# A change to a kernel

A Trainium2 kernel in raw Bass. Each change is traced through the code before it is run; then its result is given, and at the end why.

## The inputs

From the reference program:

~~~python
kernel_name = 'mk_sandwich_d1_jaxref_r8_98fb61'
~~~

The reference program's inputs, by name, type and shape:

~~~text
L0_attn_x: float32 [1, 2048, 128]
L0_attn_W_hg: float32 [256, 128]
L0_attn_W_out: float32 [128, 128]
L0_ffn_wqkv: float32 [2, 128, 1536]
L0_ffn_q_scale: float32 [2, 64]
L0_ffn_k_scale: float32 [2, 64]
L0_ffn_wo: float32 [2, 512, 128]
L0_ffn_ln_g: float32 [2, 128]
L0_ffn_ln_b: float32 [2, 128]
L0_ffn_w1: float32 [2, 128, 682]
L0_ffn_b1: float32 [2, 682]
L0_ffn_w2: float32 [2, 341, 128]
L0_ffn_b2: float32 [2, 128]
~~~

## The kernel

This version passes the check below. Parts that the changes do not touch are left out, as marked.

~~~python
from contextlib import ExitStack
import numpy as np
import concourse.bass as bass
from concourse import mybir
F32 = mybir.dt.float32
F32R = mybir.dt.float32r
BF16 = mybir.dt.bfloat16
I32 = mybir.dt.int32
ALU = mybir.AluOpType
ACT = mybir.ActivationFunctionType
AX = mybir.AxisListType
P = 128
DIM = 128
N = 2048
HEADS, DH, WINDOW = 8, 64, 64
INNER = HEADS * DH
PAIRS = HEADS // 2
HID = int(DIM * 4 * 2 / 3)
DEPTH = 2
TILES = N // P
GT = 4
GROUPS = TILES // GT
GTOK = GT * P
LAST = DEPTH * GROUPS
CHUNKS = [(0, 128), (128, 128), (256, HID - 256)]
TAIL = HID - 256
TABW = 4 * DH
MASKED = -1.0e30
LN_EPS = 1e-5
NORM_FLOOR = 1e-24
RSQRT_SEED = 0x5F3759DF
CHAIN = {0: 5, 1: 6}
# ... lines 33 to 39 left out
    scale = base[None, :] ** power[:, None]
# ... lines 41 to 52 left out
def sandwich_kernel(nc, x, w_hg_t, w_out_t, wqkv, wo, ln_g, ln_b, w1, b1, w2, b2,
                    tables, head_scales, consts, out):
    ctx = ExitStack()
    with ctx:
        def sb(name, shape, dt=F32):
            return ctx.enter_context(nc.sbuf_tensor(name, shape, dt))
        def sem(name):
            return ctx.enter_context(nc.semaphore(name))
        group_in = nc.dram_tensor("group_in", (LAST, 1 + GTOK, DIM), F32, kind="Internal").ap()
        def tiles_of(ap):
            return ap.rearrange("(k p) d -> p k d", p=P)
        def group_tiles(ap, g):
            return ap[:, GT * g:GT * g + GT, :] if isinstance(g, int) else ap[:, bass.ds(GT * g, GT), :]
# ... lines 66 to 68 left out
        ident = const[:, 0:P]
# ... lines 70 to 81 left out
        wo_sb = [sb(f"wo_sb{l}", [P, 4, DIM]) for l in range(DEPTH)]
        w2_sb = [sb(f"w2_sb{l}", [P, 3, DIM]) for l in range(DEPTH)]
        lngb = [sb(f"lngb{l}", [P, 2]) for l in range(DEPTH)]
        b1_sb = [sb(f"b1_sb{l}", [P, 6]) for l in range(DEPTH)]
        head_scale = sb("head_scale", [P, TABW])
        x_in = sb("x_in", [P, TILES, DIM])
        normed = sb("normed", [P, TILES, DIM])
# ... lines 89 to 97 left out
        x_res = sb("x_res", [P, GT, DIM])
# ... lines 99 to 118 left out
        probs_t = sb("probs_t", [P, HEADS, P])
        o_tok = sb("o_tok", [P, INNER])
        o_t = sb("o_t", [P, 4, P])
        x_attn = sb("x_attn", [P, GT + 1, DIM])
        x_early = sb("x_early", [P, 2, DIM])
        h2 = sb("h2", [P, GT, DIM])
        h2_t = sb("h2_t", [P, GTOK])
        h2_hi, h2_lo = sb("h2_hi", [P, GTOK], F32R), sb("h2_lo", [P, GTOK], F32R)
        gelu_g = sb("gelu_g", [P, 3, GTOK])
        gated = sb("gated", [P, 3, GTOK])
        y = sb("y", [P, GT, DIM])
        y_out = sb("y_out", [P, GT, DIM])
# ... lines 131 to 133 left out
        bank = [ctx.enter_context(nc.psum_tensor(f"bank{i}", [P, 512], F32)) for i in range(4)]
        upper = ctx.enter_context(nc.psum_tensor("upper", [P, 4, 512], F32))
# ... lines 136 to 140 left out
        misc_bank = bank[7]
        pt_bank = s_bank
        o_bank = bank[2]
        up_bank = [(bank[3], bank[4]), (bank[0], bank[1]), (bank[7], bank[2])]
        ht_bank, h2t_bank = bank[3], bank[4]
# ... lines 146 to 159 left out
        early_moved = sem("early_moved")
# ... lines 161 to 171 left out
        h2_var, h2_floored, h2_dev = sem("h2_var"), sem("h2_floored"), sem("h2_dev")
        y_var, y_floored, y_dev = sem("y_var"), sem("y_floored"), sem("y_dev")
        qt_done, kt_done, q_saved, k_saved, v_saved = sem("qt_done"), sem("kt_done"), sem("q_saved"), sem("k_saved"), sem("v_saved")
        s_done, max_ready, exp_done = sem("s_done"), sem("max_ready"), sem("exp_done")
        pt_done, pt_saved0, pt_saved1 = sem("pt_done"), sem("pt_saved0"), sem("pt_saved1")
        pv_done, o_ready, ot_done, ot_saved = sem("pv_done"), sem("o_ready"), sem("ot_done"), sem("ot_saved")
        wo_done, xa_ready = sem("wo_done"), sem("xa_ready")
        h2_in, carry_in, h2_ready = sem("h2_in"), sem("carry_in"), sem("h2_ready")
        h2t_done, h2t_saved, h2_split = sem("h2t_done"), sem("h2t_saved"), sem("h2_split")
        up_done, gelu_done, gated_done = sem("up_done"), sem("gelu_done"), sem("gated_done")
        down_done, y_read, y_ready = sem("down_done"), sem("y_read"), sem("y_ready")
        out_ready, stored = sem("out_ready"), sem("stored")
        FIRST_LAYER = 32 * GROUPS
        y_normed = sem("y_normed")
# ... lines 186 to 188 left out
        def need(eng, s, value):
            if isinstance(value, int) and value <= 0:
                return
            eng.wait_ge(s, value)
            if eng.engine == mybir.EngineType.SP and not isinstance(value, int):
                settle(eng)
# ... lines 195 to 204 left out
                    self.first = self.t % TILES == 0
                else:
                    self.valid, self.layer, self.first = True, layer, False
        def passes(eng, body, steps=None):
            body(-1, 0)
            body(0, 0)
            for layer in range(DEPTH):
                G0, G1 = GROUPS * layer + 1, GROUPS * (layer + 1) - 1
                if steps:
                    steps.enter()
                with eng.Fori(G0, G1) as G:
                    if steps:
                        steps.at(G - G0, CHAIN[layer])
                    body(G, layer)
                if steps:
                    steps.leave(G1 - G0)
                body(G1, layer)
                body(G1 + 1, layer)
        class Steps:
            def __init__(self, eng, s):
                self.eng, self.sem, self.base, self.n = eng, s, 0, 0
            def mark(self, ins):
# ... lines 227 to 243 left out
        PIECES = 5
        @block.sync
        def _(sp):
# ... lines 247 to 282 left out
            def load_residual(G, j):
                need(sp, xa_ready, GT * (G - 1) + j + 1)
                sp.dma_start(x_res[:, j, :], group_in[G, 1 + j * P:1 + (j + 1) * P, :]).then_inc(res_in[j], 16)
            def load_h2(F):
                need(sp, xa_ready, GT * F + GT)
                need(sp, early_moved, F + 1)
                sp.dma_start(h2[0:1, :, 64:128], x_attn[P - 1:P, 0:GT, 64:128]).then_inc(h2_in, 16)
                sp.dma_start(h2[:, :, 0:64], x_attn[:, 1:GT + 1, 0:64]).then_inc(h2_in, 16)
                sp.dma_start(h2[1:113, :, 64:128], x_attn[0:112, 1:GT + 1, 64:128]).then_inc(h2_in, 16)
                sp.dma_start(h2[113:128, :, 64:128], x_attn[112:127, 1:GT + 1, 64:128]).then_inc(h2_in, 16)
            def load_carry(F):
                need(sp, h2_in, 64 * (F + 1))
                ends = isinstance(F, int) and F % GROUPS == GROUPS - 1
                last = zeros[P - 1:P, 64:128] if ends else x_attn[P - 1:P, GT, 64:128]
                sp.dma_start(x_attn[P - 1:P, 0, 64:128], last).then_inc(carry_in, 16)
            def store(F, layer):
                if layer == 0:
                    need(sp, y_ready, F + 1)
                    sp.dma_start(tiles_of(group_in[F + GROUPS, 1:1 + GTOK, :]), y[:, :, :]).then_inc(stored, 16)
                    if not (isinstance(F, int) and F == GROUPS - 1):
                        sp.dma_start(group_in[F + GROUPS + 1, 0:1, :], y[P - 1:P, GT - 1, :]).then_inc(stored, 16)
                else:
                    need(sp, out_ready, F - GROUPS + 1)
                    sp.dma_start(by_group(out)[F - GROUPS], y_out[:, :, :]).then_inc(stored, 16)
                need(sp, carry_in, 16 * (F + 1))
            def store_mixed(g):
                sp.dma_start(tiles_of(group_in[g, 1:1 + GTOK, :]), group_tiles(normed, g)).then_inc(xf_stored, 16)
                if not (isinstance(g, int) and g == GROUPS - 1):
                    src = normed[P - 1:P, GT * g + GT - 1, :]
                    sp.dma_start(group_in[g + 1, 0:1, :], src).then_inc(xf_stored, 16)
# ... lines 313 to 322 left out
            sp.wait_ge(xf_ready, GROUPS)
            store_mixed(GROUPS - 1)
            sp.wait_ge(xf_stored, 16 * (2 * GROUPS - 1))
            def body(G, layer):
                number = isinstance(G, int)
                for j in range(GT):
                    cur = At(G, j, 0, layer)
                    if j == 0 and not (number and not 0 <= G < LAST - 1):
                        load_tables(G + 1)
                        if layer == 0 or (number and G <= GROUPS):
                            need(sp, stored, 16 + 32 * (G - 1))
                        else:
                            sp.wait_ge(stored, FIRST_LAYER)
                        load_group(G + 1)
                    ffn = j == 0 and not (number and G < 1)
                    if ffn:
                        load_h2(G - 1)
                    if cur.valid and not (number and cur.t < GT):
                        load_residual(cur.group, cur.slot)
                    if cur.valid:
                        need(sp, pv_done, cur.t - 3)
                        need(sp, v_saved, cur.t + 1)
                        sp.dma_start(v_mid[cur.slot][0:64, :], v_tok[(cur.slot - 1) % GT][64:128, :]).then_inc(v_mid_in[cur.slot], 16)
                        sp.dma_start(v_mid[cur.slot][64:128, :], v_tok[cur.slot][0:64, :]).then_inc(v_mid_in[cur.slot], 16)
                    if ffn:
                        load_carry(G - 1)
                        if number and G == LAST:
                            store(LAST - 2, DEPTH - 1)
                if not (number and (G < 1 or G == LAST - 1)):
                    store(G - 1, (G - 1) // GROUPS if number else layer)
            passes(sp, body)
            sp.wait_ge(stored, FIRST_LAYER + 16 * GROUPS)
        @block.gpsimd
        def _(pool):
# ... lines 357 to 389 left out
            def deviation_roots(n, variance_in, floored_in, done):
                pool.wait_ge(variance_in, n)
                pool.tensor_tensor(floored[:, 2 * HEADS:], mean_var[:, 0:GT, 1], eps[:, :], ALU.add).then_inc(floored_in, 1)
                pool.wait_ge(floored_in, n)
                pool.tensor_tensor(rn[:, 2 * HEADS:], floored[:, 2 * HEADS:], minus_half[:, 0:GT], ALU.pow).then_inc(done, 1)
            pool.wait_ge(init_done, 5)
            def body(G, layer):
                number = isinstance(G, int)
                for j in range(GT):
                    cur = At(G, j, 0, layer)
                    t = cur.t
                    if cur.valid:
                        pool.wait_ge(q_rot, 2 * (t + 1))
                        pool.wait_ge(k_rot, 2 * (t + 1))
                        need(pool, kt_done, t - 1)
                        pool.tensor_tensor(rot[cur.par][:, :, 0:32], rot_cos[:, :, 0:32], rot_sin[:, :, 32:64], ALU.add).then_inc(rot_added, 1)
                        pool.tensor_tensor(rot[cur.par][:, :, 32:64], rot_cos[:, :, 32:64], rot_sin[:, :, 0:32], ALU.add).then_inc(rot_added, 1)
                    if not (number and not 0 <= G < LAST - 1):
                        scale_table(G + 1, j)
                    if cur.valid:
                        norm_roots(t)
                    if j == 1 and not (number and G < 1):
                        deviation_roots(G, h2_var, h2_floored, h2_dev)
                    if j == 3 and (G > GROUPS if number else layer == DEPTH - 1):
                        deviation_roots(G - GROUPS, y_var, y_floored, y_dev)
                    if cur.valid:
                        pool.wait_ge(rn_ready, t + 1)
                        pool.wait_ge(rot_added, 2 * (t + 1))
                        pool.tensor_tensor(rot[cur.par][:, :, :], rot[cur.par][:, :, :],
                                           rn[:, 0:2 * HEADS].unsqueeze(2).broadcast_to([P, 2 * HEADS, DH]),
                                           ALU.mult).then_inc(rot_scaled, 1)
                    if not number and layer == 0 and j == 2:
                        low_half(G)
                    if cur.valid and cur.slot == 0 and not (number and G < 0):
                        pool.wait_ge(k_saved, t)
                        pool.wait_ge(s_done, 2 * (t - GT + 1))
                        settle(pool)
                        if cur.first:
                            pool.memset(k_t[:, :, 0:WINDOW], 0.0).then_inc(k_carried, 1)
                        else:
                            pool.tensor_copy(k_t[:, :, 0:WINDOW], k_t[:, :, GTOK:GTOK + WINDOW]).then_inc(k_carried, 1)
                    if j == 3 and (G > GROUPS if number else layer == DEPTH - 1):
                        g = G - 1 - GROUPS
                        pool.wait_ge(y_normed, g + 1)
                        pool.tensor_tensor(y_out[:, :, :], y_out[:, :, :], group_tiles(x_in, g), ALU.add).then_inc(out_ready, 1)
            passes(pool, body)
        W_IN = 16 * DEPTH * 12
        @block.tensor
        def _(pe):
            def product3(out_ap, lhs, rhs, lhs_lo, rhs_lo, rhs_lo_ready=None):
                pe.matmul(out_ap, lhs, rhs, start=True, stop=False)
                pe.matmul(out_ap, lhs_lo, rhs, start=False, stop=False)
# ... lines 442 to 488 left out
                        h = half * HEADS + 2 * p
                        last = pe.transpose(b[:, p * P:(p + 1) * P], rot[a.par][:, h:h + 2, :].rearrange("p h d -> p (h d)"), ident)
                    last.then_inc(ready, 1)
            def transpose_o(a):
                pe.wait_ge(o_ready, a.t + 1)
                need(pe, xa_ready, a.t)
                for c in range(4):
                    last = pe.transpose(misc_bank[:, c * P:(c + 1) * P], o_tok[:, c * P:(c + 1) * P], ident)
                last.then_inc(ot_done, 1)
            def project_qkv(a):
                pe.wait_ge(ht_hi, a.group + 1)
                pe.wait_ge(ht_lo, a.group + 1)
                need(pe, q_rot, 2 * a.t)
                need(pe, k_rot, 2 * a.t)
# ... lines 503 to 511 left out
            def transpose_probs(a, half):
                pe.wait_ge(exp_done, 2 * a.t + 1 + half)
                for h in range(4 * half, 4 * half + 4):
                    last = pe.transpose(pt_bank[half][:, (h % 4) * P:(h % 4 + 1) * P], probs[:, h, :], ident)
                last.then_inc(pt_done, 1)
            def project_out(a):
                pe.wait_ge(ot_saved, a.t + 1)
                for c in range(4):
                    last = pe.matmul(misc_bank[:, 0:DIM], o_t[:, c, :], wo_sb[a.layer][:, c, :],
                                     start=(c == 0), stop=(c == 3))
                last.then_inc(wo_done, 1)
            def scores(a):
                if a.slot == 0:
# ... lines 525 to 557 left out
            def transpose_h2(F):
                pe.wait_ge(h2_ready, F + 1)
                for k in range(GT):
                    last = pe.transpose(h2t_bank[:, k * P:(k + 1) * P], h2[:, k, :], ident)
                last.then_inc(h2t_done, 1)
            def feed_forward(F, layer, t_now):
                taken = min(t_now, DEPTH * TILES) if isinstance(F, int) else t_now
                pe.wait_ge(h2t_saved, 2 * F + 1)
                for c, (c0, cn) in enumerate(CHUNKS):
                    if c == 1:
                        pe.wait_ge(q_rot, 2 * taken)
                        pe.wait_ge(k_rot, 2 * taken)
                        pe.wait_ge(squared, 2 * taken)
                    if c == 2:
                        pe.wait_ge(ot_saved, min(t_now - 3, DEPTH * TILES) if isinstance(F, int) else t_now - 3)
                        pe.wait_ge(xa_ready, min(t_now - 4, DEPTH * TILES) if isinstance(F, int) else t_now - 4)
                        pe.wait_ge(o_ready, min(t_now - 2, DEPTH * TILES) if isinstance(F, int) else t_now - 2)
                    cols = [slice(part * HID + c0, part * HID + c0 + cn) for part in range(2)]
                    for part, (b, w) in enumerate(zip(up_bank[c], cols)):
                        if c == 0 and part == 1:
                            pe.wait_ge(h2t_saved, 2 * F + 2)
                            settle(pe)
                        pe.matmul(b[0:cn, :], w1_hi[layer][:, w], h2_hi[:, :], start=True, stop=False)
                        pe.matmul(b[0:cn, :], w1_lo[layer][:, w], h2_hi[:, :], start=False, stop=False)
                    if c == 0:
                        pe.wait_ge(h2_split, F + 1)
                        settle(pe)
                    for b, w in zip(up_bank[c], cols):
                        last = pe.matmul(b[0:cn, :], w1_hi[layer][:, w], h2_lo[:, :], start=False, stop=True)
                    last.then_inc(up_done, 1)
                for c, (c0, cn) in enumerate(CHUNKS):
                    pe.wait_ge(gated_done, 3 * F + c + 1)
                    for k in range(GT):
                        rows = cn + 1 if c == 2 else cn
                        last = pe.matmul(y_bank[:, k * P:(k + 1) * P], gated[0:rows, c, k * P:(k + 1) * P],
                                         w2_sb[layer][0:rows, c, :], start=(c == 0 and k == 0), stop=(c == 2),
                                         skip_group_check=True)
                last.then_inc(down_done, 1)
            pe.wait_ge(init_done, 5)
            pe.wait_ge(const_bf, 3)
            pe.wait_ge(w_ffn_in, W_IN)
            pe.wait_ge(low_split, PIECES)
            transpose_inputs(0)
            def body(G, layer):
                number = isinstance(G, int)
                if number and G == GROUPS - 1:
                    pe.wait_ge(w_high, 2 * DEPTH)
                    pe.wait_ge(w_split, 4)
                for j in range(GT):
                    cur, prev, mid, done, after = (At(G, j, back, layer) for back in range(5))
                    ffn = j == 2 and not (number and G < 1)
                    if cur.valid:
                        project_qkv(cur)
                    if after.valid:
                        project_out(after)
                    if mid.valid:
                        transpose_probs(mid, 0)
                        transpose_probs(mid, 1)
                    if prev.valid:
                        if j == 3:
                            pe.wait_ge(y_read, G + 1)
                        transpose_qk(prev)
                    if done.valid:
                        transpose_o(done)
                    if mid.valid:
                        mix_values(mid)
                    if prev.valid:
                        pe.wait_ge(q_saved, prev.t + 1)
                        pe.wait_ge(k_saved, prev.t + 1)
                    if j == 0 and not (number and not 0 <= G < LAST - 1):
                        transpose_inputs(G + 1)
                    if ffn:
                        transpose_h2(G - 1)
                    if prev.valid:
                        scores(prev)
                    if ffn:
                        feed_forward(G - 1, (G - 1) // GROUPS if number else layer, cur.t + 1 if not number
                                     else min(cur.t + 1, DEPTH * TILES + 4))
            passes(pe, body)
        @block.scalar
        def _(act):
            act.wait_ge(w_mix_in, 32)
# ... lines 640 to 684 left out
            def exponentials(a, half):
                act.wait_ge(max_ready, 2 * a.t + 1 + half)
                if half == 0:
                    need(act, pt_done, 2 * a.t)
                    need(act, o_ready, a.t - 1)
                for h in range(4 * half, 4 * half + 4):
                    last = act.activation(probs[:, h, :], s_bank[half][:, (h % 4) * P:(h % 4 + 1) * P], ACT.Exp,
                                          bias=neg_max[a.par][:, h:h + 1], accum_out=row_sum[a.par][:, h:h + 1])
                last.then_inc(exp_done, 1)
            def body(G, layer):
                number = isinstance(G, int)
                for j in range(GT):
                    cur, prev, mid, done = (At(G, j, back, layer) for back in range(4))
                    if mid.valid:
                        exponentials(mid, 0)
                        exponentials(mid, 1)
                    if cur.valid:
                        act.wait_ge(v_done, cur.t + 1)
                        need(act, pv_done, cur.t - 3)
                        if not (number and cur.t < GT):
                            moved = At(G, j, 3, layer)
                            act.wait_ge(v_mid_in[moved.slot], 32 * (moved.group + 1))
                        act.copy(v_tok[cur.slot][:, :], v_bank[:, :]).then_inc(v_saved, 1)
                        need(act, ss_ready, cur.t)
                        for n, (b, read) in enumerate(((q_bank, q_rot), (k_bank, k_rot))):
                            act.wait_ge(read, 2 * (cur.t + 1))
                            act.activation(sq[:, n * INNER:(n + 1) * INNER], b[:, :], ACT.Square).then_inc(squared, 1)
                    if mid.valid:
                        act.wait_ge(pt_done, 2 * mid.t + 1)
                        need(act, pv_done, mid.t)
                        act.copy(probs_t[:, 0:4, :], pt_bank[0][:, :].rearrange("p (h t) -> p h t", h=4)).then_inc(pt_saved0, 1)
                    if prev.valid:
                        act.wait_ge(qt_done, prev.t + 1)
                        need(act, s_done, 2 * prev.t)
                        act.copy(q_t[:, :, :], qt_bank[:, :].rearrange("p (c t) -> p c t", c=PAIRS)).then_inc(q_saved, 1)
                        act.wait_ge(kt_done, prev.t + 1)
                        if prev.slot == GT - 1:
                            act.wait_ge(k_carried, prev.group + 1)
                        act.copy(k_t[:, :, WINDOW + prev.slot * P:WINDOW + (prev.slot + 1) * P],
                                 kt_bank[:, :].rearrange("p (c t) -> p c t", c=PAIRS)).then_inc(k_saved, 1)
                    if done.valid:
                        act.wait_ge(ot_done, done.t + 1)
                        need(act, wo_done, done.t)
                        act.copy(o_t[:, :, :], misc_bank[:, :].rearrange("p (c t) -> p c t", c=4)).then_inc(ot_saved, 1)
                    if j == 0 and not (number and not 0 <= G < LAST - 1):
                        save_inputs(G + 1)
                    if j == 2 and not (number and G < 1):
                        F = G - 1
                        l = F // GROUPS if number else layer
                        act.wait_ge(h2t_done, F + 1)
                        for dst in (h2_hi, h2_t):
                            act.activation(dst[:, :], h2t_bank[:, :], ACT.Identity, bias=lngb[l][:, 1:2],
                                           scale=lngb[l][:, 0:1]).then_inc(h2t_saved, 1)
                        for c, (c0, cn) in enumerate(CHUNKS):
                            act.wait_ge(up_done, 3 * F + c + 1)
                            act.activation(gelu_g[0:cn, c, :], up_bank[c][1][0:cn, :], ACT.Gelu,
                                           bias=b1_sb[l][0:cn, 3 + c:4 + c]).then_inc(gelu_done, 1)
            passes(act, body)
        @block.vector
        def _(dve):
            steps = Steps(dve, dve_chain)
# ... lines 746 to 878 left out
            def variances(src, done):
                settle(dve)
                for k in range(GT):
                    last = dve.bn_stats(stats[:, k, :], src[:, k, :])
                link(last)
                settle(dve)
                for k in range(GT):
                    last = dve.bn_aggr(mean_var[:, k, :], stats[:, k, :])
                last.then_inc(done, 1)
            def normalise_tiles(dst, src, ready, n):
                dve.wait_ge(ready, n)
                for k in range(GT):
                    col = 2 * HEADS + k
                    last = dve.tensor_scalar(dst[:, k, :], src[:, k, :], mean_var[:, k, 0:1], rn[:, col:col + 1],
                                             ALU.subtract, ALU.mult)
                return last
            def save_probs(a):
                dve.wait_ge(pt_done, 2 * a.t + 2)
                need(dve, pv_done, a.t)
                dve.tensor_copy(probs_t[:, 4:8, :], pt_bank[1][:, :].rearrange("p (h t) -> p h t", h=4)).then_inc(pt_saved1, 1)
            def add_residual(a):
                dve.wait_ge(wo_done, a.t + 1)
                if isinstance(a.t, int) and a.t < GT:
                    dve.wait_ge(x_res_first, 16)
                else:
                    dve.wait_ge(res_in[a.slot], 16 * a.group)
                dst = x_early[:, a.slot, :] if a.slot < 2 else x_attn[:, a.slot + 1, :]
                dve.tensor_tensor(dst, misc_bank[:, 0:DIM], x_res[:, a.slot, :], ALU.add).then_inc(xa_ready, 1)
            def row_max(a, half):
                dve.wait_ge(s_done, 2 * a.t + 1 + half)
                need(dve, exp_done, 2 * (a.t - 1))
                src = s_bank[half][:, :].rearrange("p (h k) -> p h k", h=4)
                dve.tensor_reduce(neg_max[a.par][:, 4 * half:4 * half + 4], src, AX.X, ALU.max, negate=True).then_inc(max_ready, 1)
            def invert_sums(a):
                dve.wait_ge(exp_done, 2 * a.t + 2)
                steps.mark(dve.reciprocal(inv_sum[:, :], row_sum[a.par][:, :]))
            def divide_o(a):
                steps.catch_up()
                dve.wait_ge(pv_done, a.t + 1)
                need(dve, ot_done, a.t)
                split = lambda ap: ap.rearrange("p (c f d) -> p f c d", f=2, d=DH)
                inverse = inv_sum[:, :].rearrange("p (f c) -> p f c", f=2).unsqueeze(3).broadcast_to([P, 2, PAIRS, DH])
                dve.tensor_tensor(split(o_tok[:, :]), split(o_bank[:, :]), inverse, ALU.mult).then_inc(o_ready, 1)
            def split_h2(F):
                dve.wait_ge(h2t_saved, 2 * (F + 1))
                dve.tensor_tensor(h2_lo[:, :], h2_t[:, :], h2_hi[:, :].bitcast(F32), ALU.subtract).then_inc(h2_split, 1)
            def gate(F, layer, c, cn):
                dve.wait_ge(gelu_done, 3 * F + c + 1)
                dve.scalar_tensor_tensor(gated[0:cn, c, :], up_bank[c][0][0:cn, :], b1_sb[layer][0:cn, c:c + 1],
                                         gelu_g[0:cn, c, :], ALU.add, ALU.mult).then_inc(gated_done, 1)
            def place_early(G):
                if not (isinstance(G, int) and G >= LAST):
                    dve.wait_ge(xa_ready, GT * G + 2)
                    dve.tensor_copy(x_attn[:, 1:3, :], x_early[:, :, :]).then_inc(early_moved, 1)
            def finish_group(F, layer):
                dve.wait_ge(down_done, F + 1)
                dve.wait_ge(stored, 16 + 32 * F if layer == 0 else FIRST_LAYER)
                add = dve.tensor_tensor(y[:, :, :], y_bank[:, :].rearrange("p (k d) -> p k d", k=GT),
                                        x_attn[:, 1:GT + 1, :], ALU.add)
                add.then_inc(y_read, 1)
                dve.wait_ge(y_read, F + 2)
                dve.wait_ge(carry_in, 16 * (F + 1))
                place_early(F + 1)
                if layer == 0:
                    dve.nop().then_inc(y_ready, 1)
            def body(G, layer):
                number = isinstance(G, int)
                for j in range(GT):
                    cur, prev, mid, done, after = (At(G, j, back, layer) for back in range(5))
                    norm, ffn = (j == n and not (number and G < 1) for n in (1, 2))
                    final = j == 3 and (GROUPS < G != LAST - 1 if number else layer == DEPTH - 1)
                    if mid.valid and j != 3:
                        row_max(mid, 0)
                    if done.valid and j != 3:
                        invert_sums(done)
                    if done.valid and j != 3:
                        divide_o(done)
                    if mid.valid and j != 3:
                        row_max(mid, 1)
                    if cur.valid:
                        rotate(cur)
                    if after.valid:
                        add_residual(after)
                    if j == 0 and number and G == LAST:
                        variances(y, y_var)
                        dve.wait_ge(stored, FIRST_LAYER + 16 * (LAST - 2 - GROUPS))
                        normalise_tiles(y_out, y, y_dev, LAST - 1 - GROUPS).then_inc(y_normed, 1)
                    if mid.valid:
                        save_probs(mid)
                    if ffn:
                        normalise_tiles(h2, h2, h2_dev, G).then_inc(h2_ready, 1)
                    if cur.valid:
                        sum_squares(cur)
                    if norm:
                        dve.wait_ge(h2_in, 64 * G)
                        variances(h2, h2_var)
                    if final:
                        variances(y, y_var)
                        need(dve, stored, FIRST_LAYER + 16 * (G - 1 - GROUPS))
                        normalise_tiles(y_out, y, y_dev, G - GROUPS).then_inc(y_normed, 1)
                    if j == 0 and not (number and not 0 <= G < LAST - 1):
                        split_inputs(G + 1)
                    if ffn:
                        split_h2(G - 1)
                    if j == 2:
                        if mid.valid:
                            invert_sums(mid)
                            divide_o(mid)
                        for half in range(2):
                            if prev.valid:
                                row_max(prev, half)
                    if ffn:
                        l = (G - 1) // GROUPS if number else layer
                        for c, (c0, cn) in enumerate(CHUNKS):
                            gate(G - 1, l, c, cn)
                        finish_group(G - 1, l)
                    elif j == 2 and number and G == 0:
                        dve.nop().then_inc(y_read, 1)
                        place_early(0)
            passes(dve, body, steps)
def kernel(L0_attn_x, L0_attn_W_hg, L0_attn_W_out, L0_ffn_wqkv, L0_ffn_q_scale, L0_ffn_k_scale, L0_ffn_wo,
           L0_ffn_ln_g, L0_ffn_ln_b, L0_ffn_w1, L0_ffn_b1, L0_ffn_w2, L0_ffn_b2):
    import concourse.bacc as bacc
    from concourse.bass_utils import run_bass_kernel_spmd
    tables = np.tile(rotary_tables().reshape(GROUPS, GT, P, TABW).transpose(0, 2, 1, 3), (DEPTH, 1, 1, 1))
# ... lines 1004 to 1015 left out
    args = [nc.dram_tensor(k, a.shape, mybir.dt.from_np(a.dtype), kind="ExternalInput").ap() for k, a in arrays.items()]
    out = nc.dram_tensor("out", (N, DIM), F32, kind="ExternalOutput").ap()
# ... lines 1018 to 1021 left out
~~~

## The check

Each version is built for the chip and then run in the instruction-level simulator with its race detector on. The run must end, and the outputs must be finite and agree with the reference within bounds. A version can fail by a data race, a semaphore race, a deadlock, NaN or inf, wrong values, a read of memory that it has not written, or a refusal by the build. The simulator fills memory that was never written with NaN and refuses most reads of bytes that still belong to an earlier tile. The race detector takes semaphore waits and drains, with what follows from them, as order. Queue order serves between TensorE's matmuls and transposes, except in the row-tile case below; on another engine it does not order a compute instruction's write after an earlier compute instruction's read, whatever the distance. It also counts as data races, when nothing orders them, two engines on one PSUM bank and 32-partition quadrant, reads included; two matmuls from different row tiles of one tiling mode into one bank and quadrant; and two Pool instructions in which different Q7 cores both read or both write the same 16 partitions, the cores being counted from each operand's start partition. A wait on an engine's compute instruction covers its earlier compute instructions. Most reads of SBUF or PSUM bytes last written under another tensor's name are refused, padding included.

## Change 1, to the kernel above

~~~diff
--- before.py
+++ after.py
@@ -120,6 +120,7 @@
         o_tok = sb("o_tok", [P, INNER])
         o_t = sb("o_t", [P, 4, P])
         x_attn = sb("x_attn", [P, GT + 1, DIM])
+        x_last = normed
         x_early = sb("x_early", [P, 2, DIM])
         h2 = sb("h2", [P, GT, DIM])
         h2_t = sb("h2_t", [P, GTOK])
@@ -205,7 +206,9 @@
                     self.first = self.t % TILES == 0
                 else:
                     self.valid, self.layer, self.first = True, layer, False
-        def passes(eng, body, steps=None):
+        def tile(t):
+            return At(t // GT, t % GT, 3, DEPTH - 1)
+        def passes(eng, body, ending, steps=None):
             body(-1, 0)
             body(0, 0)
             for layer in range(DEPTH):
@@ -218,8 +221,11 @@
                     body(G, layer)
                 if steps:
                     steps.leave(G1 - G0)
-                body(G1, layer)
-                body(G1 + 1, layer)
+                if layer < DEPTH - 1:
+                    body(G1, layer)
+                    body(G1 + 1, layer)
+            body(LAST - 1, DEPTH - 1, 2)
+            ending()
         class Steps:
             def __init__(self, eng, s):
                 self.eng, self.sem, self.base, self.n = eng, s, 0, 0
@@ -285,16 +291,23 @@
                 sp.dma_start(x_res[:, j, :], group_in[G, 1 + j * P:1 + (j + 1) * P, :]).then_inc(res_in[j], 16)
             def load_h2(F):
                 need(sp, xa_ready, GT * F + GT)
-                need(sp, early_moved, F + 1)
-                sp.dma_start(h2[0:1, :, 64:128], x_attn[P - 1:P, 0:GT, 64:128]).then_inc(h2_in, 16)
-                sp.dma_start(h2[:, :, 0:64], x_attn[:, 1:GT + 1, 0:64]).then_inc(h2_in, 16)
-                sp.dma_start(h2[1:113, :, 64:128], x_attn[0:112, 1:GT + 1, 64:128]).then_inc(h2_in, 16)
-                sp.dma_start(h2[113:128, :, 64:128], x_attn[112:127, 1:GT + 1, 64:128]).then_inc(h2_in, 16)
+                src = x_attn
+                if isinstance(F, int) and F == LAST - 1:
+                    need(sp, h2t_done, F)
+                    need(sp, carry_in, 16 * F)
+                    src = x_last
+                else:
+                    need(sp, early_moved, F + 1)
+                sp.dma_start(h2[0:1, :, 64:128], src[P - 1:P, 0:GT, 64:128]).then_inc(h2_in, 16)
+                sp.dma_start(h2[:, :, 0:64], src[:, 1:GT + 1, 0:64]).then_inc(h2_in, 16)
+                sp.dma_start(h2[1:113, :, 64:128], src[0:112, 1:GT + 1, 64:128]).then_inc(h2_in, 16)
+                sp.dma_start(h2[113:128, :, 64:128], src[112:127, 1:GT + 1, 64:128]).then_inc(h2_in, 16)
             def load_carry(F):
                 need(sp, h2_in, 64 * (F + 1))
                 ends = isinstance(F, int) and F % GROUPS == GROUPS - 1
                 last = zeros[P - 1:P, 64:128] if ends else x_attn[P - 1:P, GT, 64:128]
-                sp.dma_start(x_attn[P - 1:P, 0, 64:128], last).then_inc(carry_in, 16)
+                dst = x_last if isinstance(F, int) and F == LAST - 2 else x_attn
+                sp.dma_start(dst[P - 1:P, 0, 64:128], last).then_inc(carry_in, 16)
             def store(F, layer):
                 if layer == 0:
                     need(sp, y_ready, F + 1)
@@ -304,7 +317,8 @@
                 else:
                     need(sp, out_ready, F - GROUPS + 1)
                     sp.dma_start(by_group(out)[F - GROUPS], y_out[:, :, :]).then_inc(stored, 16)
-                need(sp, carry_in, 16 * (F + 1))
+                if not (isinstance(F, int) and F == LAST - 1):
+                    need(sp, carry_in, 16 * (F + 1))
             def store_mixed(g):
                 sp.dma_start(tiles_of(group_in[g, 1:1 + GTOK, :]), group_tiles(normed, g)).then_inc(xf_stored, 16)
                 if not (isinstance(g, int) and g == GROUPS - 1):
@@ -323,9 +337,9 @@
             sp.wait_ge(xf_ready, GROUPS)
             store_mixed(GROUPS - 1)
             sp.wait_ge(xf_stored, 16 * (2 * GROUPS - 1))
-            def body(G, layer):
+            def body(G, layer, count=GT):
                 number = isinstance(G, int)
-                for j in range(GT):
+                for j in range(count):
                     cur = At(G, j, 0, layer)
                     if j == 0 and not (number and not 0 <= G < LAST - 1):
                         load_tables(G + 1)
@@ -346,11 +360,13 @@
                         sp.dma_start(v_mid[cur.slot][64:128, :], v_tok[cur.slot][0:64, :]).then_inc(v_mid_in[cur.slot], 16)
                     if ffn:
                         load_carry(G - 1)
-                        if number and G == LAST:
-                            store(LAST - 2, DEPTH - 1)
-                if not (number and (G < 1 or G == LAST - 1)):
+                if count == GT and not (number and G < 1):
                     store(G - 1, (G - 1) // GROUPS if number else layer)
-            passes(sp, body)
+            def ending():
+                load_h2(LAST - 1)
+                store(LAST - 2, DEPTH - 1)
+                store(LAST - 1, DEPTH - 1)
+            passes(sp, body, ending)
             sp.wait_ge(stored, FIRST_LAYER + 16 * GROUPS)
         @block.gpsimd
         def _(pool):
@@ -392,10 +408,13 @@
                 pool.tensor_tensor(floored[:, 2 * HEADS:], mean_var[:, 0:GT, 1], eps[:, :], ALU.add).then_inc(floored_in, 1)
                 pool.wait_ge(floored_in, n)
                 pool.tensor_tensor(rn[:, 2 * HEADS:], floored[:, 2 * HEADS:], minus_half[:, 0:GT], ALU.pow).then_inc(done, 1)
+            def add_input(g):
+                pool.wait_ge(y_normed, g + 1)
+                pool.tensor_tensor(y_out[:, :, :], y_out[:, :, :], group_tiles(x_in, g), ALU.add).then_inc(out_ready, 1)
             pool.wait_ge(init_done, 5)
-            def body(G, layer):
+            def body(G, layer, count=GT):
                 number = isinstance(G, int)
-                for j in range(GT):
+                for j in range(count):
                     cur = At(G, j, 0, layer)
                     t = cur.t
                     if cur.valid:
@@ -429,10 +448,13 @@
                         else:
                             pool.tensor_copy(k_t[:, :, 0:WINDOW], k_t[:, :, GTOK:GTOK + WINDOW]).then_inc(k_carried, 1)
                     if j == 3 and (G > GROUPS if number else layer == DEPTH - 1):
-                        g = G - 1 - GROUPS
-                        pool.wait_ge(y_normed, g + 1)
-                        pool.tensor_tensor(y_out[:, :, :], y_out[:, :, :], group_tiles(x_in, g), ALU.add).then_inc(out_ready, 1)
-            passes(pool, body)
+                        add_input(G - 1 - GROUPS)
+            def ending():
+                deviation_roots(LAST, h2_var, h2_floored, h2_dev)
+                for g in (GROUPS - 2, GROUPS - 1):
+                    deviation_roots(g + 1, y_var, y_floored, y_dev)
+                    add_input(g)
+            passes(pool, body, ending)
         W_IN = 16 * DEPTH * 12
         @block.tensor
         def _(pe):
@@ -489,11 +511,13 @@
                         h = half * HEADS + 2 * p
                         last = pe.transpose(b[:, p * P:(p + 1) * P], rot[a.par][:, h:h + 2, :].rearrange("p h d -> p (h d)"), ident)
                     last.then_inc(ready, 1)
-            def transpose_o(a):
+            def transpose_o(a, to=None):
                 pe.wait_ge(o_ready, a.t + 1)
-                need(pe, xa_ready, a.t)
+                if to is None:
+                    need(pe, xa_ready, a.t)
+                    to = misc_bank
                 for c in range(4):
-                    last = pe.transpose(misc_bank[:, c * P:(c + 1) * P], o_tok[:, c * P:(c + 1) * P], ident)
+                    last = pe.transpose(to[:, c * P:(c + 1) * P], o_tok[:, c * P:(c + 1) * P], ident)
                 last.then_inc(ot_done, 1)
             def project_qkv(a):
                 pe.wait_ge(ht_hi, a.group + 1)
@@ -514,10 +538,10 @@
                 for h in range(4 * half, 4 * half + 4):
                     last = pe.transpose(pt_bank[half][:, (h % 4) * P:(h % 4 + 1) * P], probs[:, h, :], ident)
                 last.then_inc(pt_done, 1)
-            def project_out(a):
+            def project_out(a, to=misc_bank):
                 pe.wait_ge(ot_saved, a.t + 1)
                 for c in range(4):
-                    last = pe.matmul(misc_bank[:, 0:DIM], o_t[:, c, :], wo_sb[a.layer][:, c, :],
+                    last = pe.matmul(to[:, 0:DIM], o_t[:, c, :], wo_sb[a.layer][:, c, :],
                                      start=(c == 0), stop=(c == 3))
                 last.then_inc(wo_done, 1)
             def scores(a):
@@ -560,7 +584,7 @@
                 for k in range(GT):
                     last = pe.transpose(h2t_bank[:, k * P:(k + 1) * P], h2[:, k, :], ident)
                 last.then_inc(h2t_done, 1)
-            def feed_forward(F, layer, t_now):
+            def feed_forward(F, layer, t_now, between=None):
                 taken = min(t_now, DEPTH * TILES) if isinstance(F, int) else t_now
                 pe.wait_ge(h2t_saved, 2 * F + 1)
                 for c, (c0, cn) in enumerate(CHUNKS):
@@ -575,6 +599,8 @@
                     cols = [slice(part * HID + c0, part * HID + c0 + cn) for part in range(2)]
                     for part, (b, w) in enumerate(zip(up_bank[c], cols)):
                         if c == 0 and part == 1:
+                            if between:
+                                between()
                             pe.wait_ge(h2t_saved, 2 * F + 2)
                             settle(pe)
                         pe.matmul(b[0:cn, :], w1_hi[layer][:, w], h2_hi[:, :], start=True, stop=False)
@@ -598,12 +624,12 @@
             pe.wait_ge(w_ffn_in, W_IN)
             pe.wait_ge(low_split, PIECES)
             transpose_inputs(0)
-            def body(G, layer):
+            def body(G, layer, count=GT):
                 number = isinstance(G, int)
                 if number and G == GROUPS - 1:
                     pe.wait_ge(w_high, 2 * DEPTH)
                     pe.wait_ge(w_split, 4)
-                for j in range(GT):
+                for j in range(count):
                     cur, prev, mid, done, after = (At(G, j, back, layer) for back in range(5))
                     ffn = j == 2 and not (number and G < 1)
                     if cur.valid:
@@ -633,7 +659,21 @@
                     if ffn:
                         feed_forward(G - 1, (G - 1) // GROUPS if number else layer, cur.t + 1 if not number
                                      else min(cur.t + 1, DEPTH * TILES + 4))
-            passes(pe, body)
+            def ending():
+                third, last = tile(DEPTH * TILES - 2), tile(DEPTH * TILES - 1)
+                project_out(tile(DEPTH * TILES - 3))
+                transpose_probs(last, 0)
+                transpose_probs(last, 1)
+                transpose_o(third)
+                mix_values(last)
+                transpose_h2(LAST - 2)
+                project_out(third)
+                transpose_o(last, pt_bank[0])
+                feed_forward(LAST - 2, DEPTH - 1, DEPTH * TILES + 3, lambda: project_out(last, pt_bank[1]))
+                pe.wait_ge(y_read, LAST)
+                transpose_h2(LAST - 1)
+                feed_forward(LAST - 1, DEPTH - 1, DEPTH * TILES + 4)
+            passes(pe, body, ending)
         @block.scalar
         def _(act):
             act.wait_ge(w_mix_in, 32)
@@ -691,9 +731,26 @@
                     last = act.activation(probs[:, h, :], s_bank[half][:, (h % 4) * P:(h % 4 + 1) * P], ACT.Exp,
                                           bias=neg_max[a.par][:, h:h + 1], accum_out=row_sum[a.par][:, h:h + 1])
                 last.then_inc(exp_done, 1)
-            def body(G, layer):
+            def save_probs(a):
+                act.wait_ge(pt_done, 2 * a.t + 1)
+                need(act, pv_done, a.t)
+                act.copy(probs_t[:, 0:4, :], pt_bank[0][:, :].rearrange("p (h t) -> p h t", h=4)).then_inc(pt_saved0, 1)
+            def save_o(a, src=misc_bank):
+                act.wait_ge(ot_done, a.t + 1)
+                need(act, wo_done, a.t)
+                act.copy(o_t[:, :, :], src[:, :].rearrange("p (c t) -> p c t", c=4)).then_inc(ot_saved, 1)
+            def save_h2(F, l, dst):
+                act.wait_ge(h2t_done, F + 1)
+                act.activation(dst[:, :], h2t_bank[:, :], ACT.Identity, bias=lngb[l][:, 1:2],
+                               scale=lngb[l][:, 0:1]).then_inc(h2t_saved, 1)
+            def gelus(F, l):
+                for c, (c0, cn) in enumerate(CHUNKS):
+                    act.wait_ge(up_done, 3 * F + c + 1)
+                    act.activation(gelu_g[0:cn, c, :], up_bank[c][1][0:cn, :], ACT.Gelu,
+                                   bias=b1_sb[l][0:cn, 3 + c:4 + c]).then_inc(gelu_done, 1)
+            def body(G, layer, count=GT):
                 number = isinstance(G, int)
-                for j in range(GT):
+                for j in range(count):
                     cur, prev, mid, done = (At(G, j, back, layer) for back in range(4))
                     if mid.valid:
                         exponentials(mid, 0)
@@ -710,9 +767,7 @@
                             act.wait_ge(read, 2 * (cur.t + 1))
                             act.activation(sq[:, n * INNER:(n + 1) * INNER], b[:, :], ACT.Square).then_inc(squared, 1)
                     if mid.valid:
-                        act.wait_ge(pt_done, 2 * mid.t + 1)
-                        need(act, pv_done, mid.t)
-                        act.copy(probs_t[:, 0:4, :], pt_bank[0][:, :].rearrange("p (h t) -> p h t", h=4)).then_inc(pt_saved0, 1)
+                        save_probs(mid)
                     if prev.valid:
                         act.wait_ge(qt_done, prev.t + 1)
                         need(act, s_done, 2 * prev.t)
@@ -723,23 +778,29 @@
                         act.copy(k_t[:, :, WINDOW + prev.slot * P:WINDOW + (prev.slot + 1) * P],
                                  kt_bank[:, :].rearrange("p (c t) -> p c t", c=PAIRS)).then_inc(k_saved, 1)
                     if done.valid:
-                        act.wait_ge(ot_done, done.t + 1)
-                        need(act, wo_done, done.t)
-                        act.copy(o_t[:, :, :], misc_bank[:, :].rearrange("p (c t) -> p c t", c=4)).then_inc(ot_saved, 1)
+                        save_o(done)
                     if j == 0 and not (number and not 0 <= G < LAST - 1):
                         save_inputs(G + 1)
                     if j == 2 and not (number and G < 1):
                         F = G - 1
                         l = F // GROUPS if number else layer
-                        act.wait_ge(h2t_done, F + 1)
                         for dst in (h2_hi, h2_t):
-                            act.activation(dst[:, :], h2t_bank[:, :], ACT.Identity, bias=lngb[l][:, 1:2],
-                                           scale=lngb[l][:, 0:1]).then_inc(h2t_saved, 1)
-                        for c, (c0, cn) in enumerate(CHUNKS):
-                            act.wait_ge(up_done, 3 * F + c + 1)
-                            act.activation(gelu_g[0:cn, c, :], up_bank[c][1][0:cn, :], ACT.Gelu,
-                                           bias=b1_sb[l][0:cn, 3 + c:4 + c]).then_inc(gelu_done, 1)
-            passes(act, body)
+                            save_h2(F, l, dst)
+                        gelus(F, l)
+            def ending():
+                third, last = tile(DEPTH * TILES - 2), tile(DEPTH * TILES - 1)
+                exponentials(last, 0)
+                exponentials(last, 1)
+                save_probs(last)
+                save_o(third)
+                save_h2(LAST - 2, DEPTH - 1, h2_hi)
+                save_o(last, pt_bank[0])
+                save_h2(LAST - 2, DEPTH - 1, h2_t)
+                gelus(LAST - 2, DEPTH - 1)
+                for dst in (h2_hi, h2_t):
+                    save_h2(LAST - 1, DEPTH - 1, dst)
+                gelus(LAST - 1, DEPTH - 1)
+            passes(act, body, ending)
         @block.vector
         def _(dve):
             steps = Steps(dve, dve_chain)
@@ -896,14 +957,16 @@
                 dve.wait_ge(pt_done, 2 * a.t + 2)
                 need(dve, pv_done, a.t)
                 dve.tensor_copy(probs_t[:, 4:8, :], pt_bank[1][:, :].rearrange("p (h t) -> p h t", h=4)).then_inc(pt_saved1, 1)
-            def add_residual(a):
+            def add_residual(a, src=misc_bank):
                 dve.wait_ge(wo_done, a.t + 1)
                 if isinstance(a.t, int) and a.t < GT:
                     dve.wait_ge(x_res_first, 16)
                 else:
                     dve.wait_ge(res_in[a.slot], 16 * a.group)
                 dst = x_early[:, a.slot, :] if a.slot < 2 else x_attn[:, a.slot + 1, :]
-                dve.tensor_tensor(dst, misc_bank[:, 0:DIM], x_res[:, a.slot, :], ALU.add).then_inc(xa_ready, 1)
+                if isinstance(a.t, int) and a.group == LAST - 1:
+                    dst = x_last[:, a.slot + 1, :]
+                dve.tensor_tensor(dst, src[:, 0:DIM], x_res[:, a.slot, :], ALU.add).then_inc(xa_ready, 1)
             def row_max(a, half):
                 dve.wait_ge(s_done, 2 * a.t + 1 + half)
                 need(dve, exp_done, 2 * (a.t - 1))
@@ -927,26 +990,28 @@
                 dve.scalar_tensor_tensor(gated[0:cn, c, :], up_bank[c][0][0:cn, :], b1_sb[layer][0:cn, c:c + 1],
                                          gelu_g[0:cn, c, :], ALU.add, ALU.mult).then_inc(gated_done, 1)
             def place_early(G):
-                if not (isinstance(G, int) and G >= LAST):
+                if not (isinstance(G, int) and G >= LAST - 1):
                     dve.wait_ge(xa_ready, GT * G + 2)
                     dve.tensor_copy(x_attn[:, 1:3, :], x_early[:, :, :]).then_inc(early_moved, 1)
-            def finish_group(F, layer):
+            def sum_group(F, layer, attended):
                 dve.wait_ge(down_done, F + 1)
                 dve.wait_ge(stored, 16 + 32 * F if layer == 0 else FIRST_LAYER)
                 add = dve.tensor_tensor(y[:, :, :], y_bank[:, :].rearrange("p (k d) -> p k d", k=GT),
-                                        x_attn[:, 1:GT + 1, :], ALU.add)
+                                        attended[:, 1:GT + 1, :], ALU.add)
                 add.then_inc(y_read, 1)
                 dve.wait_ge(y_read, F + 2)
+            def finish_group(F, layer):
+                sum_group(F, layer, x_attn)
                 dve.wait_ge(carry_in, 16 * (F + 1))
                 place_early(F + 1)
                 if layer == 0:
                     dve.nop().then_inc(y_ready, 1)
-            def body(G, layer):
+            def body(G, layer, count=GT):
                 number = isinstance(G, int)
-                for j in range(GT):
+                for j in range(count):
                     cur, prev, mid, done, after = (At(G, j, back, layer) for back in range(5))
                     norm, ffn = (j == n and not (number and G < 1) for n in (1, 2))
-                    final = j == 3 and (GROUPS < G != LAST - 1 if number else layer == DEPTH - 1)
+                    final = j == 3 and (G > GROUPS if number else layer == DEPTH - 1)
                     if mid.valid and j != 3:
                         row_max(mid, 0)
                     if done.valid and j != 3:
@@ -959,10 +1024,6 @@
                         rotate(cur)
                     if after.valid:
                         add_residual(after)
-                    if j == 0 and number and G == LAST:
-                        variances(y, y_var)
-                        dve.wait_ge(stored, FIRST_LAYER + 16 * (LAST - 2 - GROUPS))
-                        normalise_tiles(y_out, y, y_dev, LAST - 1 - GROUPS).then_inc(y_normed, 1)
                     if mid.valid:
                         save_probs(mid)
                     if ffn:
@@ -995,7 +1056,39 @@
                     elif j == 2 and number and G == 0:
                         dve.nop().then_inc(y_read, 1)
                         place_early(0)
-            passes(dve, body, steps)
+            def gates(F, layer):
+                for c, (c0, cn) in enumerate(CHUNKS):
+                    gate(F, layer, c, cn)
+            def normalise_out(g):
+                need(dve, stored, FIRST_LAYER + 16 * g)
+                normalise_tiles(y_out, y, y_dev, g + 1).then_inc(y_normed, 1)
+            def ending():
+                third, last = tile(DEPTH * TILES - 2), tile(DEPTH * TILES - 1)
+                row_max(last, 0)
+                invert_sums(third)
+                divide_o(third)
+                row_max(last, 1)
+                add_residual(tile(DEPTH * TILES - 3))
+                save_probs(last)
+                invert_sums(last)
+                normalise_tiles(h2, h2, h2_dev, LAST - 1).then_inc(h2_ready, 1)
+                divide_o(last)
+                add_residual(third)
+                split_h2(LAST - 2)
+                add_residual(last, pt_bank[1])
+                gates(LAST - 2, DEPTH - 1)
+                dve.wait_ge(h2_in, 64 * LAST)
+                variances(h2, h2_var)
+                sum_group(LAST - 2, DEPTH - 1, x_attn)
+                normalise_tiles(h2, h2, h2_dev, LAST).then_inc(h2_ready, 1)
+                variances(y, y_var)
+                split_h2(LAST - 1)
+                normalise_out(GROUPS - 2)
+                gates(LAST - 1, DEPTH - 1)
+                sum_group(LAST - 1, DEPTH - 1, x_last)
+                variances(y, y_var)
+                normalise_out(GROUPS - 1)
+            passes(dve, body, ending, steps)
 def kernel(L0_attn_x, L0_attn_W_hg, L0_attn_W_out, L0_ffn_wqkv, L0_ffn_q_scale, L0_ffn_k_scale, L0_ffn_wo,
            L0_ffn_ln_g, L0_ffn_ln_b, L0_ffn_w1, L0_ffn_b1, L0_ffn_w2, L0_ffn_b2):
     import concourse.bacc as bacc
~~~

### Trace

1. Hunks in order.
- `x_last = normed`: alias of an SBUF tensor.
- `tile(t)`, and `passes` with `ending`: group 7 runs `body(7, 1, 2)` and `body(8)` goes.
- SP: `load_h2(7)` reads `x_last`; `load_carry(6)` writes `x_last` slot 0; `store(7)` drops its carry wait; new `ending`.
- Pool: `add_input`, `ending` (h2_dev, y_dev, out_ready).
- PE: tile 31 goes through `pt_bank[0]` and `pt_bank[1]`; `between`; `ending`.
- ACT: helpers split out; `ending` puts `save_o(31)` between the two h2 saves.
- DVE: group 7 residuals go to `x_last`; `place_early(7)` is dropped; `sum_group`, `ending`.

2. Tile indices. `At.__init__` is partly left out. `load_h2(F)` at j=0 of G=F+1 needs xa_ready 4F+4, fed by `after` (back 4), so t = 4G + j + 3 - back. Then `tile(t)`, with back 3, gives t. LAST=8, 32 tiles. `body(7,1,2)` covers cur 31, prev 30-31, mid 29-30, done 28-29, after 27-28. Left for `ending`: mid 31, done 30-31, after 29-31, feed-forward 6 and 7. The PE, ACT and DVE endings each cover that list.

3. Can the four queues deadlock? DVE `row_max(31,0)` needs s_done 63, from `scores(31)` in body(7) j=1. `divide_o(30)` needs pv_done 31 and ot_done 30, both from j=1. `row_max(31,1)` gives max_ready 64, ACT gives exp_done 64, PE gives pt_done 64. `add_residual(29)` needs wo_done 30, the first PE step of the ending. PE `transpose_o(30)` needs o_ready 31 and xa_ready 30, both available. `mix_values(31)` is left out in its body; its inputs come from both `save_probs(31)`. DVE `normalise_tiles(h2...)` needs h2_dev 7, from Pool at j=1, which `count=2` keeps. Then transpose_h2(6), ACT `save_o(30)`, `project_out(30)`, `divide_o(31)`, `transpose_o(31)`, `save_o(31)` (wo_done 31) follow.

4. Feed-forward 6. PE waits h2t_saved 13, writes bank 3, runs `project_out(31, pt_bank[1])` on ot_saved 32, then waits h2t_saved 14. ACT issues h2_hi, save_o(31), h2_t: the same order. DVE reaches `split_h2(6)` after `add_residual(30)` (wo_done 31) without needing tile 31. `add_residual(31)` follows with wo_done 32, before the gates. No cycle appears.

5. Are banks 7 and 2 free at c=2? t_now=35 gives ot_saved 32, xa_ready 31, o_ready 32. xa_ready 31 covers tile 30, the last reader of bank 7, because tile 31 is read from `pt_bank[1]`. o_ready 32 covers bank 2.

6. Is `pt_bank` safe for tile 31? `transpose_o(31)` needs o_ready 32, and `divide_o(31)` waits pv_done 32. The mix used probs_t, whose lower half is ACT's copy from bank [0] and upper half DVE's from bank [1], so both reads precede, given the waits in left-out `mix_values`. ACT reads [0] while PE could touch [1] only after ot_saved 32. Could s_bank coincide with an up or y bank? At j=2 of a loop trip `scores(prev)` comes before `feed_forward`, and ACT exponentiates that tile after the gelus, so scores survive the feed-forward; s_bank must be apart. The open accumulation in bank 3 is in another bank from `project_out`'s group, and the Trainium skill's PSUM page ties `first_mm` clearing to one bank.

7. `x_last` bytes. `normed` is F32 [P,16,128]; slots 0-4 fit. Tiles 28-31 write slots 1-4 when `a.group == LAST - 1`, with integer t. Tile 27 has group 6 and stays in x_attn slot 4. Slot 0, row 127, columns 64:128 comes from `load_carry(6)`, and `load_h2(7)` needs carry_in 112. Every other byte read by the four DMAs lies in slots 1-4, or in row 127 of slots 0-3. xa_ready 32 covers the former. Earlier DMA reads of `normed` end at xf_stored 112, which SP waits for before the body; DVE follows through res_in. Later unseen users of `normed` cannot be checked.

8. h2 overwrite: `need(sp, h2t_done, F)` is 7, after PE read h2 for group 6, itself after DVE normalised it. h2_in goes 448 to 512; SP already waited 448 in `load_carry(6)`. The dropped early_moved and carry waits match moves and DMAs that no longer exist.

9. DVE write-after-read, as its queue gives no order here. inv_sum: `divide_o(30)` reads it, `invert_sums(31)` writes. exp_done 64 depends on max_ready 64 from `row_max(31,1)`, later than the divide, so it is covered. y: `normalise_out(2)` reads and `sum_group(7)` writes; down_done 8 depends on the group 7 gates, issued after the normalise. mean_var: `link(last)` before bn_aggr waits for the last bn_stats, which covers DVE's earlier reads. stats: between two `variances` DVE waits h2_dev or y_dev, which Pool raises after h2_var or y_var from the earlier bn_aggr. Pool's mean_var read is covered by h2_dev 8, then y_dev 3.

10. rn and floored on Pool: h2 root 8 waits h2_var 8; y root 3 waits y_var 3, which DVE raises after `normalise_tiles(h2...)` waited h2_dev 8. y root 4 waits y_var 4, after y_dev 3 was consumed. Loop trips G=5,6 gave y_var 1,2, so counts agree.

11. Outputs. `normalise_out(2)` waits stored 128+32, from stores F=4,5; g=3 waits 128+48, from `store(6)`. SP runs load_h2(7), store(6) on out_ready 3, store(7) on out_ready 4. load_h2(7) needs only xa_ready 32 and h2t_done 7, so it cannot block on a store behind it. Store 6 is issued after store 5 was seen complete, so the stored thresholds have one meaning each. The final wait 128+64 is met.

12. Feed-forward 7. PE waits y_read 8 (nop 1, groups 0-6), which covers gates and gelus of 6 and the y_bank read. ACT's h2_hi and h2_t saves wait h2t_done 8, after PE's reads and DVE's split. DVE's gated and h2_lo writes follow down_done 7. Clamped waits are 32 for tiles and 64 for q_rot.

13. Marks: `invert_sums` and `link` outside the loops are counted with plain numbers; `leave` still closes layer 1. The Steps body is partly unseen.

14. Weighing: no fault found. The riskiest new access is the reuse of `normed` as `x_last`, closed by `sp.wait_ge(xf_stored, 16 * (2 * GROUPS - 1))` for its visible readers, with `pe.wait_ge(y_read, LAST)` next in weight. The forecast is a pass.

Verdict before the run: it passes the check (chance of passing: 86 in 100).

### Result

The version passed the check. It also gave the right result on a Trainium2 chip.

## Why change 1 passed

A near version failed with a data race:

~~~text
RaceCondition: Single-core race (core 0)
READ(normed) without proper synchronization with prior op WRITE(normed) that updates carry_in to 112, but this READ only waited on carry_in >= 96. Both are SDMA packets (numbered per (queue, engine) ring, over the whole run, in the order their producers registered them): prior is packets on HWDGE queue of SP (qSPDynamicHW) engines 0,1,2,3,4,5,6,7,8,9,10,11,12,13,14,15 (#215 on engine 0); current is packets on HWDGE queue of SP (qSPDynamicHW) engines 0,1,2,3 (#216 on engine 0): the two DMAs spray these bytes over their engines differently (or the simulator does not know which engine moves which [cut]
[cut]
~~~

From that version to this one:

~~~diff
--- before.py
+++ after.py
@@ -295,4 +295,5 @@
                 if isinstance(F, int) and F == LAST - 1:
                     need(sp, h2t_done, F)
+                    need(sp, carry_in, 16 * F)
                     src = x_last
                 else:
~~~

The likeliest place to break is one small strip of `normed`, now also `x_last`. `load_carry(6)` writes `x_last` row 127, slot 0, columns 64:128 by DMA and raises `carry_in` to 112. The first DMA of `load_h2(7)` reads `src[P - 1:P, 0:GT, 64:128]`, which includes that strip.

Full groups get this order from the end of `store`: `need(sp, carry_in, 16 * (F + 1))` runs before the next `load_h2`. Here `body(LAST - 1, DEPTH - 1, 2)` skips its store, and the ending calls `load_h2(LAST - 1)` before `store(LAST - 2, DEPTH - 1)`. SP's last carry wait would then be 16 * 6 = 96, from `store(5)`. The added `need(sp, carry_in, 16 * F)` waits for 16 * 7 = 112.

The near version lacks only that line. Its message names `normed`, a write that takes `carry_in` to 112, and a read that waited on 96, both on SP's HWDGE queue. The rule comes from the Trainium skill's DMA page: one queue or engine does not order a DMA's read after an earlier DMA's write, and a DMA that reads what an earlier one wrote must wait for its completion semaphore. The tile results in slots 1 to 4 are covered separately by `xa_ready` 32.

The trace in hindsight. Step 7 decided it: it found the slot 0 strip, its writer and the 112 wait.

Step 14 names the riskiest access as "closed by" the `xf_stored` wait. That wait covers only the old readers of `normed`; the near run shows the carry wait closes the strip.

Step 8, "carry waits match moves and DMAs that no longer exist", is false for DVE's dropped `carry_in` 112 wait: `load_carry(6)` still runs. It is harmless because group 7's residuals now go to `x_last`, so DVE no longer overwrites the `x_attn` slot 4 that `load_carry(6)` reads.

Step 4 is wrong that DVE reaches `split_h2(6)` "without needing tile 31". `divide_o(last)` stands before it, and its wait for `h2t_saved` 14 is met only after ACT's `save_o(31)`. No cycle follows, because PE issues `mix_values(31)` and `transpose_o(31)` before the feed-forward.

Step 11 says that `load_h2(7)` "needs only xa_ready 32 and h2t_done 7". It also needs `carry_in` 112, as step 7 says. That wait cannot block on a store behind it either, since `load_carry(6)` is issued earlier.

Steps 2, 3, 6, 7, 9 and 13 lean on left-out lines, step 6 by inferring where `s_bank` lies. The pass settles, for the check, step 7's doubt over later users of `normed`, step 3's over `mix_values` and step 13's over the counts.

To carry over. When a change peels an iteration and moves or skips a call such as `store`, list the semaphore waits inside that call and check that each DMA read of DMA-written bytes still has its completion wait before it, even on the same queue.
